# A change to a kernel

A Trainium2 kernel in raw Bass. Each change is traced through the code before it is run; then its result is given, and at the end why.

## The inputs

From the reference program:

~~~python
kernel_name = 'mk_hybrid_d2_jaxref_r8_256fc8'
~~~

The reference program's inputs, by name, type and shape:

~~~text
L0_attn_a_x: float32 [2, 1024, 128]
L0_attn_a_w_in: float32 [384, 128]
L0_attn_a_w_out: float32 [128, 128]
L0_attn_b_norm1_w: float32 [128]
L0_attn_b_norm2_w: float32 [128]
L0_attn_b_g_wq: float32 [128, 128]
L0_attn_b_g_kv_down: float32 [128, 32]
L0_attn_b_g_k_up: float32 [32, 32]
L0_attn_b_g_v_up: float32 [32, 32]
L0_attn_b_g_wo: float32 [128, 128]
L0_attn_b_l_wq: float32 [128, 128]
L0_attn_b_l_wk: float32 [128, 32]
L0_attn_b_l_wv: float32 [128, 32]
L0_attn_b_l_wo: float32 [128, 128]
L0_ffn_w_freq_real: float32 [128, 128]
L0_ffn_w_freq_imag: float32 [128, 128]
L0_ffn_bias: float32 [128]
L1_attn_a_W: float32 [128, 128]
L1_attn_a_b: float32 [128]
L1_attn_b_sf_w: float32 [128, 128]
L1_attn_b_sf_b: float32 [128]
L1_attn_b_mask: float32 [128, 128]
L1_attn_b_wq: float32 [128, 128]
L1_attn_b_bq: float32 [128]
L1_attn_b_wk: float32 [128, 128]
L1_attn_b_bk: float32 [128]
L1_attn_b_wv: float32 [128, 128]
L1_attn_b_bv: float32 [128]
L1_attn_b_wo: float32 [128, 128]
L1_attn_b_bo: float32 [128]
L1_attn_b_ff1_w: float32 [512, 128]
L1_attn_b_ff1_b: float32 [512]
L1_attn_b_ff2_w: float32 [128, 512]
L1_attn_b_ff2_b: float32 [128]
L1_attn_b_g1: float32 [128]
L1_attn_b_b1: float32 [128]
L1_attn_b_g2: float32 [128]
L1_attn_b_b2: float32 [128]
L1_attn_b_g3: float32 [128]
L1_attn_b_b3: float32 [128]
L1_ffn_input_ids: int32 [2, 64]
L1_ffn_gate_w: float32 [16, 128]
L1_ffn_gate_b: float32 [16]
L1_ffn_w13: float32 [16, 128, 128]
L1_ffn_w2: float32 [16, 128, 64]
L1_ffn_w13_s: float32 [128, 128]
L1_ffn_w2_s: float32 [128, 64]
~~~

## The kernel

This version passes the check below. Parts that the changes do not touch are left out, as marked.

~~~python
from contextlib import ExitStack
import numpy as np
import concourse.bass as bass
from concourse import mybir
F32 = mybir.dt.float32
BF16 = mybir.dt.bfloat16
BF16_NP = mybir.dt.np(BF16)
ALU = mybir.AluOpType
ACT = mybir.ActivationFunctionType
AX = mybir.AxisListType
B, S, E = 2, 1024, 128
T = B * S
CH = 512
NC = T // CH
CB = S // CH
P = 128
H, D = 16, E // 16
KVH = 4
G = 4
NG = H // G
KT = S // P
VW = 2 * D
ROWS = 9 * D
PAD = 64
SL = S + PAD
XROWS = 16
WIN_A, WIN_L = 64, 32
HB = P // 2
W_A, W_L = P + WIN_A, HB + WIN_L
NEG = -1e30
SCALE = float(1.0 / np.sqrt(np.float32(D)))
NE, INTER, TOPK = 16, 64, 4
# ... lines 33 to 37 left out
AW, AG, AL, AR = 0, 1, 2, 3
# ... lines 39 to 46 left out
    ("l_wq", 128), ("l_wqr", 128), ("l_wk", 32), ("l_wkr", 32), ("l_wv", 32), ("l_wo", 128),
    ("f_re", 128), ("f_im", 128), ("loc_w", 128),
    ("sf_w", 128), ("sf_m", 128), ("r_wq", 128), ("r_wk", 128), ("r_wv", 128), ("r_wo", 128), ("r_bv", 128),
    ("ff1", FF), ("ff2", FF), ("gate_w", NE), ("gate_b", NE),
    ("w_gate", NPAIR * 128 + INTER), ("w_up", NPAIR * 128 + INTER), ("w_down", NPAIR * 128 + 128),
]
VCOLS = ["n1", "n2", "f_b", "loc_b", "sf_b", "r_bq", "r_bk", "r_bo", "ff1_b0", "ff1_b1", "ff1_b2", "ff1_b3",
# ... lines 54 to 62 stand in the diff
    for name, n in spec:
        out[name] = (at, at + n)
        at += n
    return out, at
WAT, WN = columns(WCOLS)
CAT, CN = columns(CCOLS)
BAT, BN = columns(BCOLS)
VAT = {name: i for i, name in enumerate(VCOLS)}
def build(nc, xt, wp, vp, cp, bp, rope_q, rope_k, bias_q, bias_k, out):
    ctx = ExitStack()
    with ctx:
        def sb(name, shape, dt):
            return ctx.enter_context(nc.sbuf_tensor(name, shape, dt))
        def sem(name):
            return ctx.enter_context(nc.semaphore(name))
        x = sb("x", [P, T], F32)
        hz = sb("hz", [P, G * (S + SL) // 2], F32)
        h, z = hz[:, 0:T], hz[:, T:2 * T]
        wsb = sb("wsb", [P, WN], F32)
        vsb = sb("vsb", [P, len(VCOLS)], F32)
        csb = sb("csb", [P, CN], F32)
        bsb = sb("bsb", [P, BN], BF16)
        eps = sb("eps", [P, 6], F32)
        fm = sb("fm", [P, 128], F32)
        g_kv = sb("g_kv", [P, 2 * P + KVH * D], F32)
        rq = sb("rq", [P, G * (S + SL) // 2], F32)
        rope = rq[:, 0:2 * S].rearrange("p (k s) -> p k s", k=2)
        qd = rq[:, 2 * S:2 * S + T + WIN_L]
        nsq = sb("nsq", [P, NC, CH], F32)
        nrr = sb("nrr", [P, NC, CH], F32)
        vbuf = sb("vbuf", [P, B * KT * H * VW], F32)
        aux = sb("aux", [P, 6 * CH], F32)
        mxq = sb("mxq", [P, B, G * KT], F32)
        mxt = aux[0:G * KT, 0:4 * P].rearrange("p (k i s) -> p k i s", k=2, i=2)
        mxp = aux[0:G * KT, 4 * P:7 * P].bitcast(BF16).rearrange("p (k i s) -> p k i s", k=2, i=3)
        stf = sb("stf", [P, B * G * (S + SL) // 2], F32)
        work = sb("work", [P, 16 * CH], F32)
        stacks = []
        for room in (stf[:, 0:G * (S + SL) // 2], stf[:, G * (S + SL) // 2:], rq[:], hz[:]):
            half = room.bitcast(BF16)
# ... lines 103 to 111 stand in the diff
        kz = stf[:, 0:NG * T].rearrange("p (g t) -> p g t", g=NG)
        kn = z
        probs = work[:].rearrange("p (n h s) -> p n h s", n=4, h=G)
        half_out = [t[:].rearrange("p c s -> p (c s)") for t in (nsq, nrr)]
        guess, inverse = aux[:, 0:CH], aux[:, CH:2 * CH]
        nums = aux[:, 2 * CH:2 * CH + T]
        wbf = work[:, 0:12 * CH].bitcast(BF16).rearrange("p (t b i s) -> p t b i s", t=2, b=B, i=3)
        qf = work[:, 12 * CH:14 * CH].rearrange("p (m s) -> p m s", m=2)
        rem = work[:, 14 * CH:16 * CH].rearrange("p (m s) -> p m s", m=2)
        rope_t = work[:, 0:12 * CH].rearrange("p (m k s) -> p m k s", m=4, k=3)
# ... lines 122 to 125 left out
        moe = work[:, 0:12 * CH].rearrange("p (k m s) -> p k m s", k=6, m=2)
# ... lines 127 to 130 left out
        ffh = work[:, 0:8 * CH].rearrange("p (m k s) -> p m k s", m=2, k=4)
        ps = ctx.enter_context(nc.psum_tensor("ps", [P, 8, CH], F32))
        def bank(i):
            return ps[:, i, :]
        def two(i):
            return ps[:, i:i + 2, :].rearrange("p a s -> p (a s)")
        def w_(name, rows=P):
            a, b = WAT[name]
            return wsb[0:rows, a:b]
        def d_(name):
            return wd[:, DENSE.index(name), :]
        def by_head(cols):
# ... lines 143 to 145 left out
        def c_(name, rows=P):
            a, b = CAT[name]
            return csb[0:rows, a:b]
        def b_(name):
            a, b = BAT[name]
            return bsb[:, a:b]
        def v_(name, rows=P):
# ... lines 153 to 225 left out
        q = dict(
# ... lines 227 to 240 left out
            ex=sem("probs_by_scalar"),
# ... lines 242 to 245 left out
            oc=sem("out_copied"),
# ... lines 247 to 256 left out
        GLOBAL_COUNTS = dict(mm=8, t=8, rot=8, sq=8, var=8, ln=8, r=8, q=4, kn=4, kz=9, v=4, vf=4, sc=144, ex=144, mk=40,
                             pv=72, oc=8, sel=2, whole=3, den=2, ld=2, r0=2, u=2, rv=2, each=8, o=5)
        WINDOW_COUNTS = dict(vf=4, vg=8, sc=64, ex=64, pv=16, oc=8, sel=2, whole=3, den=2, ld=2, r0=2, u=2, rv=2,
                             each=8, o=5)
        LOCAL_COUNTS = dict(GLOBAL_COUNTS, sc=32, ex=32, mk=16, pv=16, oe=4, oc=4, o=6)
        WAS = {a: {k: sum(n.get(k, 0) for n in (WINDOW_COUNTS, GLOBAL_COUNTS, LOCAL_COUNTS)[0:a]) for k in q}
               for a in (AW, AG, AL, AR)}
        s_wd = sem("weights_by_head")
# ... lines 265 to 270 stand in the diff
        w_n = sem("max_step")
        w_l = [sem(f"max_rows_loaded{b}") for b in range(2)]
        block = ctx.enter_context(nc.Block())
        def nrm(n):
            return [
                (x, z, "ln", None, None, (s_x, None)),
# ... lines 277 to 289 left out
        N_OF = {AW: 0, AG: 3, AL: 4, AR: 10}
        TWINS = {2: (3, 1e-6, 3), 8: (9, 1e-5, 4)}
        def second(n, c):
            return 4 * n + 4 * (c // 2) + c % 2 + 1
        def first(n, c):
# ... lines 295 to 297 left out
        def first_factor(n, c):
            return 4 * n + NC + c + 1 if n == 2 else first(n, c)
# ... lines 300 to 305 left out
        EARLY = {AW: 3, AG: 3, AL: 2, AR: 3}
# ... lines 307 to 309 left out
        def part_of(a, late):
            lo, hi = (CH * EARLY[a], T) if late else (0, CH * EARLY[a])
            w = (hi - lo) // 4
            return lo, w, CH * EARLY[a] // 4 if late else 0
        def divided_up_to(a, c):
            lo, w, _ = part_of(a, 0)
# ... lines 316 to 346 left out
        PASSES = [(b, g) for b in range(B) for g in range(NG)]
        def columns_of(g, ones):
            lo = D * (g % 2) + 2 * D * (g // 2 if not ones else 1 - g // 2)
            return slice(lo, lo + D)
# ... lines 351 to 357 left out
            if len(d) == 1:
                return heads[:, :, 0:P].unsqueeze(2)
            return heads.rearrange("p h (k s) -> p h k s", s=P)[:, :, 0::d[1] // P, :]
        def slot(u):
            return 2 * ((u + 1) % 3)
        def probs_of(n):
# ... lines 364 to 375 stand in the diff
                qs, ks = stacks[k]
                sp.dma_start(qs[ROWS:ROWS + XROWS], bias_q[:, G * k:G * (k + 1), :]).then_inc(w_st[k], 16)
                sp.dma_start(ks[ROWS:ROWS + XROWS], bias_k[:, G * k:G * (k + 1), :]).then_inc(w_st[k], 16)
            def x_load(c):
                sp.dma_start(ch(x, c), xt[:, c * CH:(c + 1) * CH]).then_inc(s_x[c], 16)
            n_first = CAT["dft_c"][0]
# ... lines 382 to 389 left out
            zeros = aux[0:B * NG * 3 * D // 2, 0:G * PAD].bitcast(BF16)
            sp.dma_start(scr_k.rearrange("b g d i h s -> (b g d i h) s")[:, 0:PAD], zeros).then_inc(s_pad, 16)
# ... lines 392 to 399 left out
            def store_part(b, t, i):
                sp.wait_ge([p_1, p_2, p_3][i], 2 * (CB * b + CB - 1) + t + 1)
                if t:
                    to = scr_k[b, :, :, i].rearrange("g d h s -> (g d) h s")[:, :, PAD:SL]
# ... lines 404 to 480 left out
        def _(pool):
            def third_parts():
                for m in range(2 * NC):
                    c, t = m // 2, m % 2
                    pool.wait_ge(p_2, m + 1)
                    part = wbf[:, t, c // CB, :, (c % CB) * CH:(c % CB + 1) * CH]
                    nc.gpsimd.tensor_tensor(part[:, 2], rem[:, t], part[:, 1], ALU.subtract).then_inc(p_3, 1)
            def set_value_columns(a):
                heads_own = a in (AW, AR)
                nc.gpsimd.memset(vbuf[:, B * KT * P:], 0.0).then_inc(s_vz, 1)
                pool.wait_ge(s_vz, {AW: 1, AG: 4, AR: 7}[a])
# ... lines 492 to 517 left out
            def even_pair_numerators(a, b):
                was = WAS[a]
                pool.wait_ge(q["oc"], was["oc"] + COPIES[a] // 4 * (2 * b + 1))
                nc.gpsimd.tensor_scalar(nums[:, b * S:(b + 1) * S], half_out[0][:, b * S:(b + 1) * S],
                                        c_("part")[:, 0:1], None, ALU.mult).then_inc(q["sel"], 1)
            def relu_attention():
# ... lines 524 to 528 left out
                for n in range(NS * len(PASSES)):
# ... lines 530 to 534 left out
                    if i in MASKED:
                        pool.wait_ge(q["ex"], was["ex"] + n + 1)
                        cells = diagonal_of(probs_of(n)[:, 0:2], i)
                        nc.gpsimd.tensor_tensor(cells, cells, c_("keep").unsqueeze(1).unsqueeze(1)
                                                .broadcast_to(list(cells.shape)), ALU.mult).then_inc(q["mk"], 1)
# ... lines 540 to 548 left out
            nc.gpsimd.memset(aux[:, 0:G * PAD], 0.0).then_inc(s_zero, 1)
# ... lines 550 to 556 left out
            for name in DENSE:
                if name in ("l_wk", "l_wkr"):
                    src = shared_key(w_(name))
                else:
                    src = w_(name).rearrange("p (g d h) -> p h g d", g=NG, d=D)
                nc.gpsimd.tensor_copy(by_head(d_(name)), src).then_inc(s_wd, 1)
# ... lines 563 to 569 left out
            for c in range(NC):
                pool.wait_ge(n_r, first_factor(2, c))
                pool.wait_ge(n_z, first(2, c))
# ... lines 573 to 581 left out
            for v in range(B * KT):
# ... lines 583 to 585 left out
                nc.gpsimd.tensor_tensor(blk, blk, c_("offdiag"), ALU.mult).then_inc(l_p, 1)
# ... lines 587 to 590 left out
        def _(act):
            def hidden_factor(n, c):
                act.wait_ge(n_ln, first(n, c))
                nc.scalar.activation(nsq[:, c], nsq[:, c], ACT.Exp, scale=-0.5).then_inc(n_r, 1)
            def norm(n):
                src, _, kind, _, _, _ = nrm(n)
                for c in range(NC):
# ... lines 598 to 600 left out
                    else:
                        wait_source(act, n, c)
                        nc.scalar.activation(nsq[:, c], ch(src, c), ACT.Square).then_inc(n_sq, 1)
                if n in TWINS:
                    _, e2, at = TWINS[n]
                    for c0 in range(0, NC, 2):
                        for c in (c0, c0 + 1):
                            act.wait_ge(n_var, squared_up_to(n, c))
                            nc.scalar.activation(nrr[:, c], bank(4 + c), ACT.Ln, scale=1.0 + e2,
                                                 bias=eps[:, at:at + 1]).then_inc(n_ln, 1)
                            act.wait_ge(n_ln, second(n, c))
                            nc.scalar.activation(nrr[:, c], nrr[:, c], ACT.Exp, scale=-0.5).then_inc(n_r, 1)
# ... lines 613 to 619 left out
                for c in range(NC):
# ... lines 621 to 624 left out
                    nc.scalar.activation(nrr[:, c], nrr[:, c], ACT.Exp, scale=-0.5).then_inc(n_r, 1)
            def parts():
                def part(m, n):
                    c, t = m // 2, m % 2
                    return wbf[:, t, c // CB, n, (c % CB) * CH:(c % CB + 1) * CH]
                for m in range(2 * NC + 1):
                    if m < 2 * NC:
                        act.wait_ge(p_f, m + 1)
                        nc.scalar.activation(part(m, 0), qf[:, m % 2], ACT.Copy).then_inc(p_1, 1)
                    if m:
                        act.wait_ge(p_r1, m)
                        nc.scalar.activation(part(m - 1, 1), rem[:, (m - 1) % 2], ACT.Copy).then_inc(p_2, 1)
            def reciprocal_guess(a, late):
                was, (_, w, at) = WAS[a], part_of(a, late)
                act.wait_ge(q["den"], was["den"] + late + 1)
                bias = {"bias": eps[:, 2:3]} if a == AR else {}
                own = guess[:, at:at + w]
                nc.scalar.activation(own, bank(DEN_BANK[a][late])[:, 0:w], ACT.Ln, **bias).then_inc(q["ld"], 1)
                act.wait_ge(q["ld"], was["ld"] + late + 1)
                nc.scalar.activation(own, own, ACT.Exp, scale=-1.0).then_inc(q["r0"], 1)
            def window_soft():
                for i in range(3):
                    act.wait_ge(s_sq[i], 16)
                for b in range(B):
                    act.wait_ge(s_scr[b], 16 * (6 if b else 3))
                def copy_half(k, half):
# ... lines 651 to 670 stand in the diff
            def normed_heads(a):
                was = WAS[a]
                for m in range(2 * NC + 1):
                    if m < 2 * NC:
                        rt_ = rope_t[:, m % 4]
                        act.wait_ge(q["rot"], was["rot"] + m + 1)
                        nc.scalar.activation(rt_[:, 1], rt_[:, 0], ACT.Square).then_inc(q["sq"], 1)
                    if m:
# ... lines 679 to 686 left out
                        nc.scalar.activation(rt_[:, 2], rt_[:, 2], ACT.Exp, scale=-0.5).then_inc(q["r"], 1)
                    if m and m % 2 == 0:
# ... lines 689 to 691 left out
                        for g in range(NG):
                            ins = nc.scalar.activation(
                                vq[:, 4 * c:4 * c + 4, g // 2, g % 2, columns_of(g, False)],
                                bank(6 + c % 2)[:, 0:4 * KVH * D].rearrange("p (t g d) -> p t g d", t=4, g=NG)
                                [:, :, g], ACT.Copy)
# ... lines 697 to 708 left out
            def global_soft():
                was = WAS[AG]
                for n in range(NS * len(PASSES)):
                    rotated_consumed(AG, n)
                    for k in range(2):
# ... lines 714 to 716 left out
                        nc.scalar.activation(probs_of(n)[:, 2 * k:2 * k + 2].rearrange("p h s -> p (h s)"),
                                             two(slot(2 * n + k)), ACT.Exp, scale=SCALE).then_inc(q["ex"], 1)
# ... lines 719 to 721 left out
                nc.scalar.activation(half_out[g // 2][:, b * S + CH:(b + 1) * S], bank(7), ACT.Copy)\
                    .then_inc(q["oc"], 1)
                reciprocal_guess(AG, 1)
            def local_soft():
                was = WAS[AL]
                def copy_even(k):
# ... lines 728 to 732 left out
                    nc.scalar.activation(to[:, :, W_L:P], two(6).rearrange("p (t s) -> p t s", s=P)[:, :, W_L:P],
                                         ACT.Copy).then_inc(q["oe"], 1)
                for n in range(2 * len(PASSES)):
                    rotated_consumed(AL, n)
                    for k in range(2):
# ... lines 738 to 741 left out
                        nc.scalar.activation(probs_of(n)[:, 2 * k:2 * k + 2, 0:w],
                                             ps[:, 2 * k:2 * k + 2, 0:w], ACT.Exp, scale=SCALE).then_inc(q["ex"], 1)
# ... lines 744 to 757 left out
            def relu_soft():
                was = WAS[AR]
                def copy_half(k, half):
                    b, g = PASSES[k]
                    act.wait_ge(q["pv"], was["pv"] + NS * k + LAST[half] + 1)
                    nc.scalar.activation(half_out[g // 2][:, b * S + half * CH:b * S + (half + 1) * CH],
                                         bank(6 + half), ACT.Copy).then_inc(q["oc"], 1)
                for n in range(NS * len(PASSES)):
# ... lines 766 to 769 left out
                    nc.scalar.activation(probs_of(n)[:, 0:2].rearrange("p h s -> p (h s)"),
                                         two(slot(2 * n)), ACT.Relu, scale=SCALE).then_inc(q["ex"], 1)
# ... lines 772 to 778 left out
            def loc_end():
                def copy_numerators(c):
                    act.wait_ge(l_pv, B * KT)
                    nc.scalar.activation(ch(nums, c), bank(4 + c), ACT.Copy).then_inc(d_n, 1)
# ... lines 783 to 786 left out
                nc.scalar.activation(guess, guess, ACT.Exp, scale=-1.0).then_inc(d_0, 1)
                for c in range(1, NC):
                    copy_numerators(c)
            def moe_layer(i):
# ... lines 791 to 793 left out
                for a in range(AHEAD):
# ... lines 795 to 799 left out
                    nc.scalar.activation(moe[:, 4, a % 2], bank(2 + a % 2), ACT.Copy).then_inc(e_a, 1)
# ... lines 801 to 830 left out
            for v in range(B * KT):
# ... lines 832 to 838 left out
                nc.scalar.activation(work[:, (4 + v % 2) * S:(5 + v % 2) * S],
                                     work[:, (2 + v % 2) * S:(3 + v % 2) * S], ACT.Exp).then_inc(l_e, 1)
# ... lines 841 to 861 left out
        def _(dve):
# ... lines 863 to 868 left out
            nc.vector.memzero(ps[:, 6:8, :]).then_inc(s_set, 1)
            def norm(n):
                src, dst, kind, g, b, _ = nrm(n)
                if n in TWINS:
                    _, to, _, g, b, _ = nrm(TWINS[n][0])
                    for c0 in range(0, NC, 2):
# ... lines 875 to 883 left out
                        for c in (c0, c0 + 1):
                            if n == 2:
                                nc.vector.tensor_copy(ch(dst, c), bank(c)).then_inc(n_z, 1)
                                continue
                            dve.wait_ge(n_r, first_factor(n, c))
                            nc.vector.tensor_tensor(ch(dst, c), bank(c), nsq[:, c], ALU.mult).then_inc(n_z, 1)
                    return
                for c in range(NC):
# ... lines 892 to 896 left out
                    elif g is None:
                        nc.vector.tensor_tensor(ch(dst, c), bank(c), nrr[:, c], ALU.mult).then_inc(n_z, 1)
                    else:
# ... lines 900 to 902 left out
                        nc.vector.tensor_scalar(ch(dst, c), ch(dst, c), v_(b), None, ALU.add).then_inc(n_z, 1)
            def residual(u, dst, c, bias=None, src=None):
                dve.wait_ge(s_lin, outputs(u, c))
                if u == U_SF:
                    dve.wait_ge(n_z, first(8, c))
# ... lines 908 to 921 left out
                nc.vector.tensor_tensor(ch(x, c), ch(x, c), ch(h, c), ALU.add).then_inc(s_res, 1)
            def parts():
# ... lines 924 to 929 left out
                def rest(m):
# ... lines 931 to 936 left out
                    part = wbf[:, t, c // CB, 0, (c % CB) * CH:(c % CB + 1) * CH]
                    nc.vector.tensor_tensor(rem[:, t], qf[:, t], part, ALU.subtract).then_inc(p_r1, 1)
# ... lines 939 to 948 left out
            def window_maxima():
                def step(k):
# ... lines 951 to 955 left out
                    nc.vector.tensor_scalar(top, bank(4)[0:G * KT, 0:P], -1.0, None, ALU.mult).then_inc(w_n, 1)
                    dve.wait_ge(w_n, n + 1)
                    nc.vector.tensor_copy(mxp[:, k % 2, 0], top).then_inc(w_c, 1)
                    dve.wait_ge(w_c, k + 1)
                    nc.vector.tensor_tensor(mxt[:, k % 2, 1], top, mxp[:, k % 2, 0], ALU.subtract).then_inc(w_n, 1)
                    dve.wait_ge(w_n, n + 2)
                    nc.vector.tensor_copy(mxp[:, k % 2, 1], mxt[:, k % 2, 1]).then_inc(w_n, 1)
# ... lines 963 to 988 stand in the diff
                was = WAS[a]
                def first_group_keys(c):
                    dve.wait_ge(q["kn"], was["kn"] + c + 1)
                    nc.vector.tensor_scalar(kz[:, 0, c * CH:(c + 1) * CH], ch(kn, c), group_mask(0), None, ALU.mult)\
                        .then_inc(q["kz"], 1)
                dve.wait_ge(s_rope, 16 * a)
                for m in range(2 * NC):
                    if m < 2 * NC:
                        c, rt_ = m // 2, rope_t[:, m % 4]
                        cols = slice((c % CB) * CH, (c % CB + 1) * CH)
# ... lines 999 to 1002 left out
                        nc.vector.tensor_tensor(rt_[:, 0], bank(pair(a, m)), rope[:, 0, cols], ALU.mult)
                        nc.vector.tensor_tensor(rt_[:, 1], bank(pair(a, m) + 1), rope[:, 1, cols], ALU.mult)\
                            .then_inc(q["t"], 1)
                        dve.wait_ge(q["t"], was["t"] + m + 1)
                        nc.vector.tensor_tensor(rt_[:, 0], rt_[:, 0], rt_[:, 1], ALU.add).then_inc(q["rot"], 1)
# ... lines 1008 to 1015 left out
            def global_attention():
                was = WAS[AG]
                def copy_half(k, half):
                    b, g = PASSES[k]
                    if k == 1:
                        dve.wait_ge(s_h, NC)
                    dve.wait_ge(q["pv"], was["pv"] + NS * k + LAST[half] + 1)
                    nc.vector.tensor_copy(half_out[g // 2][:, b * S + half * CH:b * S + (half + 1) * CH],
                                          bank(6 + half)).then_inc(q["oc"], 1)
                for n in range(NS * len(PASSES)):
# ... lines 1026 to 1030 left out
                    if i in MASKED:
                        dve.wait_ge(q["ex"], was["ex"] + 2 * n + 2)
                        cells = diagonal_of(probs_of(n), i)
                        nc.vector.tensor_tensor(cells, cells, c_("keep").unsqueeze(1).unsqueeze(1)
                                                .broadcast_to(list(cells.shape)), ALU.mult).then_inc(q["mk"], 1)
# ... lines 1036 to 1039 left out
            def local_attention():
                was = WAS[AL]
                band = c_("band").unsqueeze(1).unsqueeze(1).broadcast_to([P, G, 4, W_L])
                def add_odd(k):
# ... lines 1044 to 1046 left out
                    nc.vector.tensor_tensor(to[:, :, 0:W_L - HB],
                                            two(6)[:, HB:S].rearrange("p (t s) -> p t s", s=HB)[:, :, 0:W_L - HB],
                                            to[:, :, 0:W_L - HB], ALU.add).then_inc(q["oc"], 1)
                for n in range(2 * len(PASSES)):
                    dve.wait_ge(q["ex"], was["ex"] + 2 * n + 2)
                    cells = probs_of(n)[:, :, 0:4 * W_L].rearrange("p h (t s) -> p h t s", t=4)
                    nc.vector.tensor_tensor(cells, cells, band, ALU.mult).then_inc(q["mk"], 1)
# ... lines 1054 to 1060 left out
            def relu_heads():
                was = WAS[AR]
                for c in range(NC):
                    dve.wait_ge(q["mm"], was["mm"] + 2 * c + 2)
                    nc.vector.tensor_scalar(kz[:, 0, c * CH:(c + 1) * CH], bank(4 + c), rb[:, 1:2], group_mask(0),
                                            ALU.add, ALU.mult).then_inc(q["kz"], 1)
                bv = w_("r_bv")
                for c in range(NC):
                    dve.wait_ge(q["v"], was["v"] + c + 1)
                    nc.vector.tensor_tensor(vd[:, 4 * c:4 * c + 4], bank(c).rearrange("p (t e) -> p t e", t=4),
                                            bv.unsqueeze(1).broadcast_to([P, 4, P]), ALU.add).then_inc(q["vf"], 1)
            def relu_attention():
                was = WAS[AR]
                for n in range(NS * len(PASSES)):
# ... lines 1075 to 1078 left out
                    src = ps[:, slot(2 * n + 1):slot(2 * n + 1) + 2, :]
# ... lines 1080 to 1085 left out
                    lo = P if d else 0
                    hi = d[1] if len(d) == 2 else CH
# ... lines 1088 to 1096 left out
            def odd_pair_numerators(a, cols):
                nc.vector.scalar_tensor_tensor(out=nums[:, cols], in0=half_out[1][:, cols], scalar=c_("part")[:, 1:2],
                                               in1=nums[:, cols], op0=ALU.mult, op1=ALU.add).then_inc(q["whole"], 1)
            def first_numerators(a):
                was = WAS[a]
                dve.wait_ge(q["sel"], was["sel"] + 1)
                dve.wait_ge(q["oc"], was["oc"] + COPIES[a] // 2)
                odd_pair_numerators(a, slice(0, S))
            def late_numerators(a, c):
                was = WAS[a]
                dve.wait_ge(q["sel"], was["sel"] + 2)
                dve.wait_ge(q["oc"], was["oc"] + (COPIES[a] if a == AL else COPIES[a] - NC + c + 1))
                odd_pair_numerators(a, slice(c * CH, (c + 1) * CH))
            def attention_end(a, u, dst, bias=None):
                was = WAS[a]
                def reciprocal_of(late):
                    _, w, at = part_of(a, late)
# ... lines 1114 to 1122 left out
                    nc.vector.scalar_tensor_tensor(out=to, in0=to, scalar=-2.0, in1=own,
                                                   op0=ALU.add, op1=ALU.mult).then_inc(q["rv"], 1)
                def divide(late, j, n):
                    lo, w, _ = part_of(a, late)
                    cols = nums[:, lo + w * j:lo + w * (j + n)]
                    dve.wait_ge(q["each"], was["each"] + 4 * late + j + n)
                    dve.wait_ge(q["whole"], was["whole"] + max(1, -(-(lo + w * (j + n)) // CH) - 1))
# ... lines 1130 to 1238 left out
            for k in range(2):
                dve.wait_ge(s_fa, k + 1)
                nc.vector.tensor_copy(nsq[:, k, 0:128], ps[:, k, 0:128]).then_inc(s_fb, 1)
            dve.wait_ge(s_fa, 3)
            nc.vector.tensor_copy(fm[:], ps[:, 2, 0:128]).then_inc(s_fb, 1)
# ... lines 1244 to 1247 left out
            nc.vector.tensor_copy(g_kv[:, 2 * P:], ps[:, 3, 64:96]).then_inc(s_fb, 1)
            dve.wait_ge(s_fa, 5)
            nc.vector.tensor_copy(rb[:], ps[:, 4, 0:2]).then_inc(s_fb, 1)
# ... lines 1251 to 1279 left out
            for v in range(B * KT + 1):
# ... lines 1281 to 1288 left out
                if v:
# ... lines 1290 to 1292 left out
                    wt = work[:, (4 + u % 2) * S:(5 + u % 2) * S]
                    dve.wait_ge(l_p, u + 1)
                    if u % KT == 0:
                        nc.vector.tensor_copy(acc, wt).then_inc(l_acc, 1)
                    else:
                        dve.wait_ge(l_acc, u)
                        nc.vector.tensor_tensor(acc, acc, wt, ALU.add).then_inc(l_acc, 1)
            dve.wait_ge(d_0, 1)
            nc.vector.scalar_tensor_tensor(out=inverse, in0=bank(0), scalar=1e-7, in1=guess,
                                           op0=ALU.add, op1=ALU.mult).then_inc(d_u, 1)
            dve.wait_ge(d_u, 1)
            nc.vector.scalar_tensor_tensor(out=inverse, in0=inverse, scalar=-2.0, in1=guess,
                                           op0=ALU.add, op1=ALU.mult).then_inc(d_v, 1)
            for c in range(NC):
# ... lines 1307 to 1310 left out
                nc.vector.tensor_tensor(ch(x, c), ch(x, c), ch(nums, c), ALU.add).then_inc(s_res, 1)
# ... lines 1312 to 1326 left out
        def _(pe):
            def mm(o, l, r, start=True, stop=True):
                return nc.tensor.matmul(o, l, r, start=start, stop=stop, skip_group_check=True)
            def norm(n):
                src, _, kind, _, _, _ = nrm(n)
                if kind == "ln":
                    for c in range(NC):
                        wait_source(pe, n, c)
                        mm(bank(c), c_("center"), ch(src, c)).then_inc(n_cen, 1)
                for c in range(NC):
                    pe.wait_ge(n_sq, squared_up_to(n, c))
                    mm(bank(4 + c), c_("mean"), nsq[:, c]).then_inc(n_var, 1)
# ... lines 1339 to 1352 left out
            def window_attention():
                rows = ROWS + XROWS
                pe.wait_ge(p_f, 2 * NC)
                pe.wait_ge(q["vf"], NC)
                def max_unit(m):
                    k, u = m // MAX_UNITS, m % MAX_UNITS
                    if u == 0:
                        pe.wait_ge(w_st[k % 4], stack_loads(k))
                        if k:
                            pe.wait_ge(w_n, 4 * (k - 1) + 1)
# ... lines 1363 to 1376 stand in the diff
                    nc.tensor.transpose(bank(4)[0:G * KT, 0:P], mxq[:, k % 2, :], c_("ident")).then_inc(w_t, 1)
                def score_unit(n):
                    k, st, hd = n // KT, n % KT // G, n % G
                    if n % KT == 0:
                        pe.wait_ge(w_l[k % 2], 48 * (k // 2 + 1))
# ... lines 1382 to 1395 stand in the diff
                    pe.wait_ge(q["ex"], KT * k + G * (st + 1))
                    if st == 0:
                        pe.wait_ge(q["vg"], k + 1)
                        if k and g % 2 == 0:
# ... lines 1400 to 1415 stand in the diff
                transposed_maxima(0)
                for m in range(MAX_UNITS, MAX_AHEAD):
                    max_unit(m)
                for n in range(KT * len(PASSES)):
                    k, i = n // KT, n % KT
# ... lines 1421 to 1429 stand in the diff
                        values(k, 0)
                pe.wait_ge(q["ex"], KT * len(PASSES) - 1)
                denominators(AW, 0)
                values(len(PASSES) - 1, 1)
            def normed_heads(a):
                was, n = WAS[a], N_OF[a]
# ... lines 1436 to 1442 left out
                for m in range(2 * NC + 1):
                    c = m // 2
                    if m < 2 * NC:
                        if m % 2 == 0:
                            pe.wait_ge(n_z, normed(n, c))
                        if a == AG and m < 3:
                            if m == 0:
                                pe.wait_ge(n_ln, first(n - 1, 1))
                            else:
                                pe.wait_ge(n_z, first(n - 1, 2 * m - 1))
# ... lines 1453 to 1459 left out
                    if m and m % 2 == 0:
                        v = c - 1
                        if v < 2:
                            pe.wait_ge(n_z, first(n - 1, 2 + v) if a == AG else 4 * n + 3 + v)
# ... lines 1464 to 1466 left out
                    if m:
                        pe.wait_ge(q["sq"], was["sq"] + m)
                        mm(bank(pair(a, m - 1)), c_("head"), rope_t[:, (m - 1) % 4, 1]).then_inc(q["var"], 1)
# ... lines 1470 to 1484 left out
            def causal_attention(a):
# ... lines 1486 to 1489 left out
                def scores(n):
# ... lines 1491 to 1495 left out
                    for pair in range(2):
# ... lines 1497 to 1499 left out
                        if u >= 3:
# ... lines 1501 to 1503 left out
                            else:
                                pe.wait_ge(q["ex"], was["ex"] + u - 2)
                        for t, q0, w, off in SETS[i]:
                            for hd in (2 * pair, 2 * pair + 1):
                                rows = slice(32 * hd, 32 * hd + 32)
                                for half in range(2):
                                    at = b * S + t * P + HB * half
# ... lines 1511 to 1513 left out
                def values(n):
                    b, g, i = set_of(n)
                    if a == AR:
                        pe.wait_ge(q["ex"], was["ex"] + n + 1)
# ... lines 1518 to 1520 left out
                    else:
                        pe.wait_ge(q["ex"], was["ex"] + 2 * n + 2)
# ... lines 1523 to 1526 left out
                    if n >= NS and g % 2 == 0 and i < 2:
                        pe.wait_ge(q["oc"], was["oc"] + n // NS // 2 * 2 - 1 + i)
# ... lines 1529 to 1541 left out
            def local_attention():
                was = WAS[AL]
                pe.wait_ge(s_set, 5)
                def scores(n):
# ... lines 1546 to 1550 left out
                    for pair in range(2):
# ... lines 1552 to 1554 left out
                        else:
                            pe.wait_ge(q["ex"], was["ex"] + u - 1)
                        for j in range(4):
                            k0 = b * S + (4 * (n % 2) + j) * P
                            for half in range(2):
                                at = k0 + HB * half
                                for hd in (2 * pair, 2 * pair + 1):
                                    rows = slice(32 * hd, 32 * hd + 32)
# ... lines 1563 to 1565 left out
                def values(n):
# ... lines 1567 to 1571 left out
                    if n % 4 == 0 and n:
                        pe.wait_ge(q["oc"], was["oc"] + n // 4)
                    for j in range(4):
                        t = 4 * (n % 2) + j
                        for half in range(2):
# ... lines 1577 to 1579 left out
                            for lo, hi in ((q0, cut), (cut, q1)):
                                if lo == hi:
                                    continue
                                first = g % 2 == 0 and (lo in (0, HB, CH))
# ... lines 1584 to 1589 left out
                for n in range(2 * len(PASSES) + 2):
# ... lines 1591 to 1594 left out
                    if n == 2 * len(PASSES):
                        pe.wait_ge(q["ex"], was["ex"] + 4 * len(PASSES) - 1)
                        denominators(AL, 0)
            def denominators(a, late):
                was, o, (lo, w, _) = WAS[a], bank(DEN_BANK[a][late]), part_of(a, late)
                if late:
                    pe.wait_ge(q["oc"], was["oc"] + COPIES[a])
                else:
                    pe.wait_ge(q["oc"], was["oc"] + (2 if a == AL else 7))
# ... lines 1604 to 1608 left out
            def attention_end(a, wo):
                was = WAS[a]
                def on_rows(late):
                    _, w, at = part_of(a, late)
                    pe.wait_ge(q["rv"], was["rv"] + late + 1)
                    for j in range(4):
                        mm(bank(4 * late + j)[:, 0:w], c_("per_head")[32 * j:32 * j + 32],
                           inverse[32 * j:32 * j + 32, at:at + w]).then_inc(q["each"], 1)
# ... lines 1617 to 1630 left out
            def linear(u, n, lhs):
                for c in range(NC):
                    pe.wait_ge(n_z, normed(n, c))
                    if n - 1 in TWINS:
                        pe.wait_ge(n_ln, first(n - 1, c))
                    mm(bank(4 + c), lhs, ch(z, c)).then_inc(s_lin, 1)
            def moe_layer(i, n):
# ... lines 1638 to 1655 left out
                def shared_down(c):
                    rows = slice(INTER * (c % 2), INTER * (c % 2 + 1))
# ... lines 1658 to 1667 left out
                def spread(c, j):
# ... lines 1669 to 1671 left out
                    mm(bank(spread_bank(c, j)), b_("spread")[:, j * P:(j + 1) * P], ch(comb, c)).then_inc(m_gu, 1)
# ... lines 1673 to 1706 left out
            mm(ps[:, 0, 0:128], w_("f_im"), c_("dft_s"), False, True).then_inc(s_fa, 1)
            mm(ps[:, 1, 0:128], w_("f_im"), c_("dft_c"), True, False)
            mm(ps[:, 1, 0:128], w_("f_re"), c_("dft_ns"), False, True).then_inc(s_fa, 1)
            pe.wait_ge(s_fb, 2)
            mm(ps[:, 2, 0:128], nsq[:, 0, 0:128], c_("idft_c"), True, False)
            mm(ps[:, 2, 0:128], nsq[:, 1, 0:128], c_("idft_ns"), False, True).then_inc(s_fa, 1)
            a0 = WAT["g_kup"][0]
            mm(ps[:, 3, 0:96], w_("g_kvd", 32), wsb[0:32, a0:a0 + 96]).then_inc(s_fa, 1)
            mm(ps[:, 4, 0:2], c_("by_head"), vsb[:, VAT["r_bq"]:VAT["r_bq"] + 2]).then_inc(s_fa, 1)
# ... lines 1716 to 1767 left out
            for c in range(NC):
                mm(bank(c), c_("first_row")[32 * c:32 * c + 32], inverse[32 * c:32 * c + 32]).then_inc(d_r, 1)
# ... lines 1770 to 1792 left out
def bf16_parts(v):
    out, rest = [], v.astype(np.float32)
    for _ in range(3):
        part = rest.astype(BF16_NP)
        out.append(part)
        rest = rest - part.astype(np.float32)
    return out
def float_constants():
    c = np.zeros((P, CN), np.float32)
    def put(name, v):
        a, b = CAT[name]
        c[0:v.shape[0], a:b] = v
    i = np.arange(P)
# ... lines 1806 to 1811 left out
    put("ident", np.eye(P))
# ... lines 1813 to 1815 left out
    put("by_head", i[:, None] == (i % (D * G) % D * G + i // (D * G) + i % (D * G) // D * D * G)[None, :])
    put("head", (i[:, None] // D == i[None, :] // D) / D)
    den, each, dense = np.zeros((2, P, 32)), np.zeros((P, P)), np.zeros((P, P))
    for hd in range(G):
        for g in range(NG):
            k, gg, j = g // 2, g % 2, NG * hd + g
            den[k, 32 * hd + 2 * D * (1 - k) + D * gg, [j, j + 16]] = 1.0
            rows = 32 * hd + D * g + np.arange(D)
            for lane in range(NC):
                each[32 * lane + j, rows] = -1.0
            dense[(g * G + hd) * D + np.arange(D), rows] = 1.0
    put("sel_d", np.concatenate(list(den), axis=1))
# ... lines 1828 to 1835 stand in the diff
    put("keep_s", keep * np.float32(SCALE))
    ahead = np.arange(W_L)[None, :] - i[:, None] % HB
    put("band", (ahead >= 0) & (ahead < WIN_L))
    put("group", i[:, None] // D % NG == np.arange(NG)[None, :])
    put("offdiag", 1.0 - np.eye(P))
    dist = np.abs(np.arange(P * (2 * KT - 1))[None, :] - P * (KT - 1) - i[:, None]).astype(np.float32)
    near = np.float32(1.0) / (dist + np.float32(1e-7)) * (dist != 0).astype(np.float32)
    put("near", near)
    return c
def bfloat_constants():
    c = np.zeros((P, BN), np.float32)
    def put(name, v):
        a, b = BAT[name]
# ... lines 1849 to 1859 stand in the diff
            spread[32 * part + e, e // 2, e % 2, :] = 1.0
    put("spread", spread.reshape(P, -1))
    return c.astype(BF16_NP)
def rope_tables():
    q = np.zeros((2, 2, P, S), np.float32)
    for n, base in enumerate((1000000.0, 10000.0)):
        inv = np.float32(1.0) / np.float32(base) ** (np.arange(0, D, 2, dtype=np.float32) / np.float32(D))
        f = np.arange(S, dtype=np.float32)[:, None] * inv.astype(np.float32)[None, :]
# ... lines 1868 to 1873 left out
def window_bias():
    slope = np.exp2(-(np.arange(H, dtype=np.float32) + 1.0) * 8.0 / H).astype(np.float32)
# ... lines 1876 to 1878 left out
    t = np.arange(S)
    lo, odd = t % P, (t // P) % 2
    for i in range(3):
        ci = c[i].astype(np.float32)[:, None]
        q[i], k[i, :, PAD:] = lo[None], ci
        q[3 + i], k[3 + i, :, PAD:] = ci, -lo[None]
        q[6 + i], k[6 + i, :, PAD:] = P * odd[None], ci * (1 - odd)[None]
        q[9 + i], k[9 + i, :, PAD:] = P * (1 - odd)[None], ci * odd[None]
    q[12] = 1.0
    k[12, :, 0:PAD] = NEG
    k[13:16, :, PAD:] = 1.0
    return q.astype(BF16_NP), k.astype(BF16_NP)
def kernel(**inputs):
# ... lines 1892 to 1899 left out
    def put(name, a):
        lo, hi = WAT[name]
        w[0:a.shape[0], lo:hi] = a
# ... lines 1903 to 1937 left out
    lo, hi = WAT["w_down"]
# ... lines 1939 to 1957 left out
    args = [nc.dram_tensor(n, a.shape, mybir.dt.from_np(a.dtype), kind="ExternalInput").ap()
            for n, a in arrays.items()]
    args.append(nc.dram_tensor("out_x", (E, T), F32, kind="ExternalOutput").ap())
# ... lines 1961 to 1963 left out
~~~

## The check

Each version is built for the chip and then run in the instruction-level simulator with its race detector on. The run must end, and the outputs must be finite and agree with the reference within bounds. A version can fail by a data race, a semaphore race, a deadlock, NaN or inf, wrong values, a read of memory that it has not written, or a refusal by the build. The simulator fills memory that was never written with NaN and refuses most reads of bytes that still belong to an earlier tile. The race detector takes semaphore waits and drains, with what follows from them, as order. Queue order serves between TensorE's matmuls and transposes, except in the row-tile case below; on another engine it does not order a compute instruction's write after an earlier compute instruction's read, whatever the distance. It also counts as data races, when nothing orders them, two engines on one PSUM bank and 32-partition quadrant, reads included; two matmuls from different row tiles of one tiling mode into one bank and quadrant; and two Pool instructions in which different Q7 cores both read or both write the same 16 partitions, the cores being counted from each operand's start partition. A wait on an engine's compute instruction covers its earlier compute instructions. Most reads of SBUF or PSUM bytes last written under another tensor's name are refused, padding included.

## Change 1, to the kernel above

~~~diff
--- before.py
+++ after.py
@@ -54,9 +54,9 @@
          "ff2_b", "g1", "b1", "g2", "b2", "g3", "b3"]
 CCOLS = [("center", 128), ("mean", 128), ("dft_c", 128), ("dft_s", 128), ("dft_ns", 128), ("idft_c", 128), ("idft_ns", 128), ("ident", 128),
          ("ones", 128), ("head", 128), ("offdiag", 128),
-         ("sel_d", 2 * 32), ("per_head", P), ("first_row", P), ("dense", P), ("part", 2), ("band_q", W_A), ("by_head", P), ("keep", P), ("keep_s", P), ("band", W_L), ("group", G),
+         ("sel_d", 2 * 32), ("per_head", P), ("first_row", P), ("dense", P), ("part", 2), ("by_head", P), ("keep", P), ("keep_s", P), ("band", W_L), ("group", G),
          ("near", P * (2 * KT - 1))]
-BCOLS = [("ident", 128), ("band_q", 2 * W_A), ("band_a", 2 * W_A),
+BCOLS = [("ident", 128), ("band_a", 4 * P),
          ("spread", NPAIR * 128)]
 def columns(spec):
     at, out = 0, {}
@@ -103,9 +103,8 @@
             stacks.append((half[:, 0:G * S].rearrange("p (g s) -> p g s", g=G),
                            half[:, G * S:].rearrange("p (g s) -> p g s", g=G)))
         rb = sb("rb", [P, 2], F32)
-        masked = sb("masked", [P, 2, 2, W_A], BF16)
         wd = sb("wd", [P, len(DENSE), P], F32)
-        prob = work[:].rearrange("p (s g w) -> p s g w", s=2, g=G)
+        prob = work[:, 0:2 * G * CH].rearrange("p (s g w) -> p s g w", s=2, g=G)
         vd = vbuf[:, 0:B * KT * P].rearrange("p (t e) -> p t e", t=B * KT)
         vq = vbuf[:, B * KT * P:].rearrange("p (t r g c) -> p t r g c", t=B * KT, r=2, g=2)
         vr = vbuf[:, B * KT * P:].rearrange("p (k t h c) -> p k t h c", k=2, t=KT, h=G)
@@ -265,6 +264,7 @@
         s_vz = sem("value_columns_set")
         w_st = [sem(f"win_stack_loaded{i}") for i in range(4)]
         w_s = sem("max_scores")
+        w_oc = sem("win_out_copied")
         w_m = sem("max_taken")
         w_t = sem("max_transposed")
         w_c = sem("max_copied")
@@ -364,12 +364,10 @@
             return probs[:, (n + 3) % 4]
         def set_of(i):
             return PASSES[i // NS] + (i % NS,)
-        def masked_by_vector(u):
-            return u % 2 == 1
         def stack_loads(k):
             return 16 * (8 + 7 * (k // 4))
-        MAX_UNITS = 2 * KT
-        MAX_AHEAD = 3 * KT
+        MAX_UNITS = KT
+        MAX_AHEAD = 3 * KT // 2
         @block.sync
         def _(sp):
             def constant_rows(k):
@@ -651,20 +649,17 @@
                     b, g = PASSES[k]
                     act.wait_ge(q["pv"], 2 * k + 1 + half)
                     nc.scalar.activation(half_out[g // 2][:, b * S + half * CH:b * S + (half + 1) * CH],
-                                         bank(6 + half), ACT.Copy).then_inc(q["oc"], 1)
+                                         bank(6 + half), ACT.Copy).then_inc(w_oc, 1)
                 for n in range(KT * len(PASSES)):
                     k, st, hd = n // KT, n % KT // G, n % G
                     act.wait_ge(q["sc"], n + 1)
                     if k and hd == 0:
                         act.wait_ge(q["pv"], 2 * k - 1 + st)
-                    src = ps[:, 2 * (n % 2):2 * (n % 2) + 2, 0:2 * W_A]
-                    dst = prob[:, st, hd].rearrange("p (a s) -> p a s", a=2)[:, :, 0:2 * W_A]
-                    nc.scalar.activation(dst, src, ACT.Exp, scale=SCALE).then_inc(q["ex"], 1)
+                    nc.scalar.activation(prob[:, st, hd], bank(n % 2), ACT.Exp, scale=SCALE).then_inc(q["ex"], 1)
+                    if k % 2 and n % KT == 6:
+                        copy_half(k, 0)
                     if k and k % 2 == 0 and n % KT == 2:
-                        copy_half(k - 1, 0)
                         copy_half(k - 1, 1)
-                    if n == KT * len(PASSES) - 2:
-                        copy_half(k, 0)
                 reciprocal_guess(AW, 0)
                 copy_half(len(PASSES) - 1, 1)
                 reciprocal_guess(AW, 1)
@@ -963,26 +958,27 @@
                     dve.wait_ge(w_n, n + 3)
                     nc.vector.tensor_tensor(mxp[:, k % 2, 2], mxt[:, k % 2, 1], mxp[:, k % 2, 1], ALU.subtract)\
                         .then_inc(w_n, 1)
+                def add_half(k, half):
+                    b, g = PASSES[k]
+                    dve.wait_ge(w_oc, k + half)
+                    lo = 0 if half else HB
+                    cols = half_out[g // 2][:, b * S + half * CH + lo:b * S + (half + 1) * CH]
+                    nc.vector.tensor_tensor(cols, bank(2 + half)[:, lo:CH], cols, ALU.add).then_inc(q["oc"], 1)
                 for m in range(MAX_UNITS * len(PASSES)):
                     k, u = m // MAX_UNITS, m % MAX_UNITS
                     dve.wait_ge(w_s, m + 1)
-                    if masked_by_vector(u):
-                        if m >= 4:
-                            dve.wait_ge(w_m, m - 3)
-                        for j in range(2):
-                            ins = nc.vector.tensor_tensor_reduce(
-                                out=masked[:, (m // 2) % 2, j], in0=bank(4 + m % 2)[:, j * W_A:(j + 1) * W_A],
-                                in1=c_("band_q"), scale=1.0, scalar=NEG, op0=ALU.add, op1=ALU.max,
-                                accum_out=mxq[:, k % 2, 2 * u + j:2 * u + j + 1])
-                        ins.then_inc(w_m, 1)
-                    else:
-                        nc.vector.tensor_reduce(mxq[:, k % 2, 2 * u:2 * u + 2],
-                                                bank(4 + m % 2)[:, 0:2 * W_A].rearrange("p (t s) -> p t s", t=2),
-                                                AX.X, ALU.max).then_inc(w_m, 1)
+                    nc.vector.tensor_reduce(mxq[:, k % 2, 4 * u:4 * u + 4],
+                                            bank(4 + m % 2).rearrange("p (t s) -> p t s", t=4),
+                                            AX.X, ALU.max).then_inc(w_m, 1)
                     if u == MAX_UNITS - 1:
                         step(k)
-                    if k == len(PASSES) - 1 and u == KT:
-                        first_numerators(AW)
+                    n = m - MAX_AHEAD
+                    if n > 0 and n // KT % 2 == 1 and n % KT == 5:
+                        add_half(n // KT, 0)
+                    if n > KT and n // KT % 2 == 0 and n % KT == 1:
+                        add_half(n // KT - 1, 1)
+                for half in range(2):
+                    add_half(len(PASSES) - 1, half)
             def group_mask(g):
                 return c_("group")[:, g:g + 1]
             def normed_heads(a):
@@ -1363,14 +1359,14 @@
                     if m >= 2:
                         pe.wait_ge(w_m, m - 1)
                     qs, ks = stacks[k % 4]
-                    o, hd = bank(4 + m % 2), u // 4
-                    alone = masked_by_vector(u)
-                    if not alone:
-                        mm(o[:, 0:2 * W_A], b_("ident"), b_("band_q"), True, False)
-                    for j in range(2):
-                        t = 2 * (u % 4) + j
-                        ins = mm(o[:, j * W_A:(j + 1) * W_A], qs[0:rows, hd, t * P:(t + 1) * P],
-                                 ks[0:rows, hd, t * P:t * P + W_A], alone, alone or j == 1)
+                    o, hd = bank(4 + m % 2), u // 2
+                    mm(o, b_("ident"), b_("band_a"), True, False)
+                    for j in range(4):
+                        t = 4 * (u % 2) + j
+                        for half in range(2):
+                            at = t * P + half * HB
+                            ins = mm(o[half * HB:(half + 1) * HB, j * P:(j + 1) * P], qs[0:rows, hd, at:at + HB],
+                                     ks[0:rows, hd, at:at + P], False, j == 3)
                     ins.then_inc(w_s, 1)
                 def transposed_maxima(k):
                     pe.wait_ge(w_m, MAX_UNITS * (k + 1))
@@ -1382,14 +1378,14 @@
                     if n >= 2:
                         pe.wait_ge(q["ex"], n - 1)
                     qs, ks = stacks[k % 4]
-                    for half in range(2):
-                        o = bank(2 * (n % 2) + half)
-                        mm(o[:, 0:2 * W_A], b_("ident"), b_("band_a"), True, False)
-                        for j in range(2):
-                            t = 4 * st + 2 * half + j
-                            wt = min(W_A, S - t * P)
-                            ins = mm(o[:, j * W_A:j * W_A + wt], ks[0:rows, hd, PAD + t * P:PAD + (t + 1) * P],
-                                     qs[0:rows, hd, t * P:t * P + wt], False, j == 1)
+                    o = bank(n % 2)
+                    mm(o, b_("ident"), b_("band_a"), True, False)
+                    for j in range(4):
+                        for half in range(2):
+                            at = (4 * st + j) * P + half * HB
+                            w = min(P, S - at)
+                            ins = mm(o[half * HB:(half + 1) * HB, j * P:j * P + w],
+                                     ks[0:rows, hd, PAD + at:PAD + at + HB], qs[0:rows, hd, at:at + w], False, j == 3)
                     ins.then_inc(q["sc"], 1)
                 def values(k, st):
                     b, g = PASSES[k]
@@ -1400,16 +1396,18 @@
                             pe.wait_ge(q["oc"], k)
                     for j in range(4):
                         t = 4 * st + j
-                        cuts = [(t * P, min(t * P + W_A, (t // 4 + 1) * CH))]
-                        if t == 3:
-                            cuts.append((CH, t * P + W_A))
-                        for lo, hi in cuts:
-                            first = g % 2 == 0 and lo in (0, CH) and t in (0, 3)
-                            for hd in range(G):
-                                ins = mm(two(6)[32 * hd:32 * hd + 32, lo:hi], vr[:, g % 2, t, hd],
-                                         prob[:, st, hd].rearrange("p (a s) -> p a s", a=2)
-                                         [:, j // 2, (j % 2) * W_A + lo - t * P:(j % 2) * W_A + hi - t * P],
-                                         first, False)
+                        for half in range(2):
+                            rows = slice(half * HB, (half + 1) * HB)
+                            at = t * P + half * HB
+                            end = min(at + P, S)
+                            mid = min(end, (at // CH + 1) * CH)
+                            for lo, hi in ((at, mid), (mid, end)):
+                                if lo == hi:
+                                    continue
+                                first = g % 2 == 0 and lo in (half * HB, CH)
+                                for hd in range(G):
+                                    ins = mm(two(6 - 4 * half)[32 * hd:32 * hd + 32, lo:hi], vr[rows, g % 2, t, hd],
+                                             prob[rows, st, hd, j * P + lo - at:j * P + hi - at], first, False)
                     ins.then_inc(q["pv"], 1)
                 for m in range(MAX_UNITS):
                     max_unit(m)
@@ -1421,9 +1419,8 @@
                     score_unit(n)
                     if i == G and k + 1 < len(PASSES):
                         transposed_maxima(k + 1)
-                    for m in range(MAX_AHEAD + 2 * n, MAX_AHEAD + 2 * n + 2):
-                        if m < MAX_UNITS * len(PASSES):
-                            max_unit(m)
+                    if MAX_AHEAD + n < MAX_UNITS * len(PASSES):
+                        max_unit(MAX_AHEAD + n)
                     if i == 1 and k:
                         values(k - 1, 1)
                     if i == 5:
@@ -1828,8 +1825,6 @@
     put("per_head", each)
     put("first_row", -1.0 * np.repeat(i[:, None] % 32 == 0, P, axis=1))
     put("dense", dense)
-    w = np.arange(W_A)[None, :] - i[:, None] - PAD
-    put("band_q", np.where((w <= 0) & (w >= -WIN_A), 0.0, NEG))
     put("part", np.stack([i % 32 < 16, i % 32 >= 16], axis=1))
     keep = (i[None, :] >= i[:, None]).astype(np.float32)
     put("keep", keep)
@@ -1849,11 +1844,9 @@
         c[0:v.shape[0], a:b] = v
     i = np.arange(P)[:, None]
     put("ident", np.eye(P))
-    w = np.arange(W_A)[None, :]
-    ok = (i - w + PAD >= 0) & (i - w + PAD <= WIN_A)
-    put("band_q", np.tile(np.where(ok, 0.0, NEG), (1, 2)))
-    ok = (w - i >= 0) & (w - i <= WIN_A)
-    put("band_a", np.tile(np.where(ok, 0.0, NEG), (1, 2)))
+    w = np.arange(P)[None, :]
+    ok = (w - i % HB >= 0) & (w - i % HB <= WIN_A)
+    put("band_a", np.tile(np.where(ok, 0.0, NEG), (1, 4)))
     spread = np.zeros((P, NPAIR, 2, INTER), np.float32)
     for e in range(NE):
         for part in range(3):
~~~

### Trace

1. Hunks in order.
- CCOLS loses "band_q". BCOLS loses "band_q", and "band_a" becomes 4·128 columns.
- `masked` is removed; `prob` becomes `work[:, 0:4096]` as (s=2, g=4, w=512).
- New semaphore `w_oc`.
- `masked_by_vector` is removed; MAX_UNITS 16→8, MAX_AHEAD 24→12.
- Scalar: one bank per exp, the output copies increment `w_oc`, and their places move.
- Vector: `add_half` adds banks 2/3 into `half_out` and increments `q["oc"]`; all maxima use one reduce of four columns; the call `first_numerators(AW)` is dropped.
- PE maxima: four tiles in two 64-row halves into bank 4/5.
- PE scores: the same shape in bank n%2. PE values: half 0 into banks 6/7, half 1 into 2/3.
- PE loop: one max unit per score unit.
- The constants follow.

2. Constants. Band_a row i, column w is open for 0 ≤ w − i%64 ≤ 64. Maxima: a query row at+i meets key column w, token at−64+w, so i−64 ≤ w−64 ≤ i: the 65-wide window. Scores: a key at+i meets a query at+w, 0 ≤ w−i ≤ 64. Both agree, and a width of 128 covers them. The last half has at=960, w=64, so queries stay inside S. Each removed "band_q" has its printed uses and its put removed. Consistent.

3. Max units. Is mxq filled? u=0..7 writes columns 4u..4u+4, 32 = G·KT. The head is u//2 and the tile is 4(u%2)+j, so the column is 8·hd+t, as before with 2u+j. The band matmul starts the bank with first_mm over all 128 rows; the eight half matmuls accumulate into rows 0–63 or 64–127. K is 88 for each, so there is no second row tile.

4. Is bank 4 safe around the transpose? PE runs units 0–7, transpose 0, units 8–11. In the loop, n=3 issues unit 15, and n=4 runs `transposed_maxima(1)`, which needs w_m ≥ 16. Then unit 16 (u=0, k=2) waits w_n ≥ 4·1+1 = 5, the first operation of step 1, the one that reads bank 4. At the end, n=51 issues unit 63 and n=52 runs transpose 7. The counts meet.

5. Scores and exps. Score n goes to bank n%2 after ex ≥ n−1, which covers exp n−2 on that bank. Exp n reads bank n%2 after sc ≥ n+1 and writes prob[:, st, hd]. Before overwriting st, hd==0 waits pv ≥ 2k−1+st: for k=1, st=0 that is pv ≥ 1, values(0,0). Ordered.

6. Values: do bits and row tiles hold? Half 0 uses partitions 0–63 of vr and prob, half 1 uses 64–127: two row tiles, which go to banks 6/7 and 2/3, so they never share a bank. Head hd writes its own quadrant.
Half 0: t=0 gives (0,128), first at lo=0; t=4 gives (512,640), first at lo=512.
Half 1: t=0 gives (64,192), first at 64; t=3 gives (448,512),(512,576), first at 512; t=4 starts at 576 without first. The Trainium skill's PSUM page says first_mm clears the whole 2 KiB bank on the written quadrants, and a later matmul overwrites where the bit is clear, so fresh columns are overwritten and the odd g accumulates. Columns 0–63 of bank 2 stay unwritten, and `lo = 0 if half else HB` skips them in `add_half`.

7. Bank reads against writes. Copy_half(1,0) waits pv ≥ 3, that is values(1,0); values(1,1) touches only 7 and 3, while bank 6 and then bank 2 are read. Copy_half(1,1) waits pv ≥ 4. The next first, values(2,0), waits oc ≥ 2, both adds of pass 1. Adds wait w_oc ≥ k+half: 1, 2, then 3, 4, 5, 6, 7, 8. Copies on scalar come in that same order.

8. Does the interleaving deadlock? add_half(1,0) comes at m=25 (n=13) and needs the copy after exp 14. PE at n=13 runs score 13, unit 25, values(1,0). At n=14, score 14 needs ex ≥ 13, and unit 26 needs w_m ≥ 25, already given before the add. The copy then runs. add_half(1,1) at m=29 needs the copy after exp 18: PE n=17 ends with values(1,1), and unit 30 needs w_m ≥ 29. Later pairs are at n=29/33 and 45/49, then pass 7 after the loop. `denominators(AW, 0)` needs oc ≥ 7, add_half(7,0), fed by copy_half(7,0) at n=62. No cycle here. DEN_BANK stands in left-out lines.

9. The total of oc is 8, matching WINDOW_COUNTS. Pool's even_pair waits, with COPIES[AW] taken as 8 from that count, are 2 and 6: pass 1, and pass 5 with pass 3 before it. Fine.

10. Which waits went with the dropped call? It was
`if k == len(PASSES) - 1 and u == KT: first_numerators(AW)`.
That function runs `odd_pair_numerators(a, slice(0, S))`, which increments `q["whole"]` once and adds the odd pair's half_out[1] into nums columns 0–1023. With MAX_UNITS=8, u==KT could never occur, but the new text has no replacement after the loop either: only the two `add_half` calls.

11. Is it called for AW elsewhere? WINDOW_COUNTS has `whole=3`. In the passing version the call gives one, and `late_numerators` gives one per 512-column piece; its wait COPIES − NC + c + 1 yields 7 and 8 for c=2 and 3, the pieces above S. That makes 1+2 = 3. The late calls stand in left-out lines, but the diff leaves them as they were, so a version totalling 3 with the call totals 2 without it.

12. Follow it. `divide` waits `q["whole"]` ≥ was + max(1, ceil(end/512) − 1). WAS[AW] is 0. EARLY[AW]=3, so the late part is 1536..2048, and its last divide ends at 2048: 4−1 = 3. Only 2 increments can arrive before the next attention layer, which Vector itself would have to reach. Vector waits for ever, and the engines waiting on its products follow. Before that point nums 0–1023 could be divided without their odd pair, but the run never ends.

13. Weighing. The new PSUM sharing, the row tiles and the step/add interleaving close. The missing third increment of `whole` does not, and it does not depend on schedule. A lost half of the numerators would also make values wrong, but the stop comes before any output is compared. The forecast is a hang in the window layer's `attention_end`.

Verdict before the run: it deadlocks (chance of passing: 4 in 100).

### Result

The version deadlocked.

~~~text
DeadlockException: Deadlock detected!
simulate(): machine quiescent with 65 timeline(s) still parked — deadlock:
  core 0 I-197: parked on SemWait { wait: SyncWait { sync_type: semaphore, id: 175, ant_name: Some("rope_products"), wait_mode: sem_ge_imm, wait_value: Some(8), wait_reg: None }, receive_overhead_ns: 0 }
  core 0 I-2654: parked on SemWait { wait: SyncWait { sync_type: semaphore, id: 195, ant_name: Some("numerators_whole"), wait_mode: sem_ge_imm, wait_value: Some(3), wait_reg: None }, receive_overhead_ns: 7 }
  core 0 I-273: parked on SemWait { wait: SyncWait { sync_type: semaphore, id: 180, ant_name: Some("head_factor"), wait_mode: sem_ge_imm, wait_value: Some(1), wait_reg: None }, receive_overhead_ns: 35 }
[cut]
~~~

## Trying a fix

Steps 10 to 12 found this fault. The message shows I-2654 parked on "numerators_whole" for 3, the `whole` count of the last `divide`. The repair must restore `first_numerators(AW)` where `u` can reach it: `u == KT // 2` keeps its former place at score 48.

~~~diff
--- before.py
+++ after.py
@@ -973,4 +973,6 @@
                     if u == MAX_UNITS - 1:
                         step(k)
+                    if k == len(PASSES) - 1 and u == KT // 2:
+                        first_numerators(AW)
                     n = m - MAX_AHEAD
                     if n > 0 and n // KT % 2 == 1 and n % KT == 5:
~~~

At unit 60 Vector has already issued `add_half(3, 1)`, so `oc` reaches 4, and Pool needs only 2 for its first `sel`. The call gives the missing increment, and `whole` can reach 3. The remaining risks are the left-out `DEN_BANK` entry, since bank 1 still holds score 63 when the early denominators start, and a race around banks 2 and 3. There `rv` follows the last add in Vector's order, so a pass is likely. Chance of passing: 84 in 100.

The patched version passed the check.

The pass confirms the restored count and, in the simulator only (the patched version was not run on a chip), the numerators' values. The patch cures the fault, adds no needless order and gives up no part of the change. A piece that ends past column 1536 waits for the count of 3, and such a piece parked. The 2 for Pool's `sel` and the doubt about `DEN_BANK` rested on left-out lines.

## Why change 1 failed

The rule is in `divide`: its wait is for `was["whole"]`, which is 0 in this layer, plus `max(1, -(-(lo + w * (j + n)) // CH) - 1)`, an absolute count, so a piece that ends past column 1536 needs the whole 4 − 1. `WINDOW_COUNTS` gives the same total.

Before the change `u` ran to 15, so `u == KT` came true once in the last pass and supplied the increment. It also added the odd pair into `nums` columns 0 to 1023.

A chip would be harmed too (not run): the wait is unsatisfiable by the code's counts, and the Trainium skill's page on debugging hangs names unsatisfiable semaphore waits as a cause.

The trace in hindsight. The forecast was right, and by the true cause; steps 10 to 12 decided it. Step 11 rested on left-out lines for the late calls, as it says, and step 9 took `COPIES[AW]` as 8 from the counts; the result of the failing run supports the first. The pass of the patched version settles the doubts about PSUM sharing, row tiles and the step and add interleaving in steps 4 to 8 for the simulator only. The second harm that step 13 names, numerators lacking their odd pair, is gone with the same call.

To carry over. When a change drops a call, for example one made at a fixed trip of a loop that it shortens, recount every semaphore that the call increments against each wait on it. Where nothing else supplies the missing increment, a wait for the full count never ends.
